# A change to a kernel

A Trainium2 kernel in raw Bass. Each change is traced through the code before it is run; then its result is given, and at the end why.

## The inputs

From the reference program:

~~~python
kernel_name = 'mk_sandwich_d1_jaxref_r4_2e5e98'
~~~

The reference program's inputs, by name, type and shape:

~~~text
L0_attn_hidden: float32 [8, 512, 256]
L0_attn_norm1_w: float32 [256]
L0_attn_norm2_w: float32 [256]
L0_attn_g_wq: float32 [256, 256]
L0_attn_g_kv_down: float32 [256, 64]
L0_attn_g_k_up: float32 [64, 64]
L0_attn_g_v_up: float32 [64, 64]
L0_attn_g_wo: float32 [256, 256]
L0_attn_l_wq: float32 [256, 256]
L0_attn_l_wk: float32 [256, 64]
L0_attn_l_wv: float32 [256, 64]
L0_attn_l_wo: float32 [256, 256]
L0_ffn_gate_w: float32 [256, 8]
L0_ffn_w1: float32 [8, 256, 1024]
L0_ffn_w2: float32 [8, 1024, 256]
L0_ffn_w3: float32 [8, 256, 1024]
~~~

## The kernel

This version passes the check below. Parts that the changes do not touch are left out, as marked.

~~~python
from contextlib import ExitStack
import concourse.bass as bass
from concourse import mybir
import numpy as np
F32 = mybir.dt.float32
F32R = mybir.dt.float32r
BF16 = mybir.dt.bfloat16
U32 = mybir.dt.uint32
I32 = mybir.dt.int32
ALU = mybir.AluOpType
ACT = mybir.ActivationFunctionType
AX = mybir.AxisListType
P = 128
B, S, D = 8, 512, 256
H, KVH, HD, LAT = 16, 4, 16, 64
WIN = 64
E, F = 8, 1024
TT = S // P
DH = D // P
HPG = H // KVH
NQK = (H + KVH) * HD
NPROJ = NQK + KVH * HD
# ... lines 23 to 26 left out
UNROLL = 3
SPARE = UNROLL + 1
ROWS = E * REG + SPARE * MT
XW = D + 4
WGT, TOKEN, SECOND = D, D + 2, D + 3
# ... lines 32 to 37 left out
for _name, _n in (("ident", P), ("before", P), ("ones", P), ("maskB0", P), ("maskA", P), ("maskB1", P), ("maskC", P),
                  ("cos0", TT * HD), ("sin0", TT * HD), ("cos1", TT * HD), ("sin1", TT * HD),
                  ("expert", E), ("region", E), ("tile", NTILES + 2), ("place", TT), ("lane", MT // P), ("dump", MT // P)):
# ... lines 41 to 45 left out
ITEMS = ([(0, b) for b in range(4)] + [x for b in range(4, B) for x in ((1, b - 4), (0, b))]
         + [(1, b) for b in range(B - 4, B)])
NK = len(ITEMS)
ITEM = {item: k for k, item in enumerate(ITEMS)}
HALVES = range(-2, NK + 1)
HRING, VRING, NPR = 6, 3, 3
# ... lines 52 to 56 left out
CHUNK0 = [sum(KVH * CPG[l] for l, _ in ITEMS[:k]) for k in range(NK + 1)]
def steps(k):
    return KVH * CPG[ITEMS[max(k, 0)][0] if k < NK else 1]
def after(k, s, kts):
    out = []
    for i in (k - 1, k):
        if 0 <= i < NK:
            l, past = ITEMS[i][0], s + (steps(i) if i < k else 0)
            for g in range(KVH):
                for kt in kts:
                    last = CPG[l] * g + LAST[l][kt]
                    if last + 2 - last % 2 == past:
                        out.append((i, g, kt))
    return out
PARTS = (2, 0, 1)
WIDE = dict(norm=(1, 3, 4, 6), parts=(1, 2, 4), split=(2, 3, 5), out=(4, 6), turn=7, turned=8,
            project=(9, 11, 13, 15), rope=(10, 12, 14, 16), qk=(18, 19), x=15)
# ... lines 74 to 80 stand in the diff
    return [i for i, at in enumerate(places(k)[name]) if at == s and 0 <= k + 1 < NK]
FLOW = ("load", "stats0", "rstd0", "shift", "ff", "x1", "stats1", "store", "rstd1", "f", "f_turn0", "f_turn1",
        "f_turned0", "f_turned1", "logits", "picks", "ranks", "slots")
def tail_flow(b):
    k, n = 2 * b + 5, 2 * b + 6
    at = [(k, 0), (k, 7), (k, 8), (k, 9), (k, 10), (k, 12), (k, 13), (k, 14), (k, 14), (k, 15), (k, 17), (k, 17),
          (k, 18), (k, 18), (k, 19), (n, 0), (n + 1, 1), (n + 1, 3)]
    if b == 3:
        at[16:] = [(n + 1, 8), (n + 1, 9)]
    if b > 3:
        k, n = b + 9, b + 10
        at = [(k, 0), (k, 5), (k, 6), (k, 7), (k, 7), (k, 8), (k, 9), (k, 10), (k, 10), (k, 11), (n, 1), (n, 1),
              (n, 2), (n, 2), (n, 3), (n, 4), (n, 6), (n, 8)]
    if n == NK:
        at[14:] = [(n, 3), (n, 4), (n, 4), (n, 4)]
    if k == NK:
        at = [(k, s) for s in (5, 5, 5, 5, 5, 5, 5, 6, 6, 6, 7, 7, 7, 7, 8, 8, 10, 10)]
# ... lines 98 to 101 left out
def bank_table():
# ... lines 103 to 107 left out
    for k in HALVES:
        at = places(k)
        for s in range(steps(k)):
            if k + 2 < NK and s == at["turn"]:
                for f in range(DH):
                    use(("turn", k + 2, f))
            for i in parts_at("parts", k, s):
                use(("parts", k + 1, PARTS[i]))
# ... lines 116 to 119 left out
            for f in range(DH):
# ... lines 121 to 130 left out
def load_quarter(eng, A, dram, e, q):
    c, n = slice(HP * q, HP * (q + 1)), slice(HP // P * q, HP // P * (q + 1))
    for w in ("w1", "w3"):
        eng.dma_start(A["raw_" + w][:, :, c], dram[w][bass.ds(e * D, D), c].rearrange("(a p) n -> p a n", p=P)
# ... lines 135 to 137 left out
class Steps:
    def __init__(self, eng, sem, per_batch, b):
        self.eng, self.sem, self.per_batch = eng, sem, per_batch
        self.base, self.n = b * per_batch, 0
# ... lines 142 to 146 left out
    def settle(self):
        self.eng.wait_ge(self.sem, self.base + self.n)
# ... lines 149 to 152 left out
def tile_table(nc, dve, A, sb, done):
# ... lines 154 to 170 left out
    def K(name):
        at, n = CONST[name]
        return const[:, at:at + n]
# ... lines 174 to 179 left out
    no = K("expert")
    did(v.tensor_tensor(upto[:, :, :], spread(no[:, 0:1], [[1, E], [0, E]]), spread(no[:, 0:1], [[0, E], [1, E]]),
                        ALU.is_ge))
    did(v.tensor_tensor(upto[:, :, :], upto[:, :, :], spread(nt[:, 0:1], [[0, E], [1, E]]), ALU.mult))
    did(v.tensor_reduce(ends[:, :], upto[:, :, :], AX.X, ALU.add))
    tile_no = K("tile")
    did(v.tensor_tensor(past[:, :, :], spread(tile_no[:, 0:1], [[1, NT1], [0, E]]),
                        spread(ends[:, 0:1], [[0, NT1], [1, E]]), ALU.is_ge))
    did(v.tensor_tensor(of_past[:, :, :], past[:, :, :], spread(nt[:, 0:1], [[0, NT1], [1, E]]), ALU.mult))
# ... lines 189 to 191 left out
    did(v.tensor_scalar(row_f[:, :], row_f[:, :], float(MT), None, ALU.mult))
    did(v.scalar_tensor_tensor(row_f[:, :], expert_f[:, :], float(REG), row_f[:, :], ALU.mult, ALU.add))
    did(v.tensor_copy(row_i[:, :], row_f[:, :]))
    did(v.tensor_tensor(own_f[:, :, :], spread(row_f[:, 0:1], [[1, NT1], [0, MT // P]]),
                        spread(K("lane")[:, 0:1], [[0, NT1], [1, MT // P]]), ALU.add))
    did(v.tensor_scalar(live_f[:, :], expert_f[:, :], float(E), None, ALU.is_lt))
    did(v.tensor_copy(live_i[:, :], live_f[:, :]))
    at = SURE * UNROLL
# ... lines 200 to 208 left out
def attend(nc, A, dram):
    with ExitStack() as ctx:
        def sb(name, shape, dt=F32):
            return ctx.enter_context(nc.sbuf_tensor(name, shape, dt))
        def pb(name, shape, dt=F32):
            return ctx.enter_context(nc.psum_tensor(name, shape, dt))
        def sem(name):
            return ctx.enter_context(nc.semaphore(name))
        const, eps_ln, eps_rms = A["const"], A["eps_ln"], A["eps_rms"]
        counts = A["counts"]
        def K(name, rows=P):
            at, n = CONST[name]
            return const[0:rows, at:at + n]
        ident = K("ident")
        before_b = sb("before_b", [P, P], BF16)
        ones_b = sb("ones_b", [P, P], BF16)
        zeros_b = sb("zeros_b", [P, 32], BF16)
        W = [sb(f"W{l}", [P, DH, NPROJ]) for l in range(2)]
        WO = [sb(f"WO{l}", [P, KVH // 2, D]) for l in range(2)]
        gate = sb("gate", [P, DH, E])
        normw = sb("normw", [P, 2, DH])
        down = sb("down", [P, DH, LAT])
        up = sb("up", [LAT, 2 * KVH * HD])
        downT = sb("downT", [LAT, DH, P])
        Hs = sb("Hs", [P, HRING, TT, D])
        xT = sb("xT", [P, DH, S])
# ... lines 235 to 237 left out
        SS = sb("SS", [P, TT, H + KVH])
        RL = sb("RL", [P, TT, H + KVH])
        RS = sb("RS", [P, TT, H + KVH])
        hl_q = sb("hl_q", [P, 2, 2, S], F32R)
        hl_k = sb("hl_k", [KVH * HD, 2, S], F32R)
        QS = A["QS"]
        KS = sb("KS", [P, KVH, 5, S], F32R)
        VA = [sb(f"VA{n}", [P, TT, KVH, 2 * HD]) for n in range(VRING)]
# ... lines 246 to 249 left out
        OT = [sb(f"OT{n}", [P, KVH // 2, S]) for n in range(2)]
# ... lines 251 to 256 left out
        Xres = sb("Xres", [P, TT, D])
        Ff = sb("Ff", [P, 2, TT, XW])
        bias2 = sb("bias2", [P, TT])
        FT = sb("FT", [P, DH, S])
# ... lines 261 to 273 left out
        diff, expd, den = (sb(n, [P, TT]) for n in ("diff", "expd", "den"))
        token2 = sb("token2", [P, TT])
        slot_f = sb("slot_f", [P, TT, 2])
        pad_i = sb("pad_i", [P, E], I32)
        base = sb("base", [P, E])
        SC = [pb(f"SC{n}", [P, 1024]) for n in range(2)]
        OP = pb("OP", [P, 512])
        PR = [pb(f"PR{n}", [P, 512]) for n in range(NPR)]
        q_stack = [nc.dram_tensor(f"q_stack{n}", [2, 2, HD, 2 * HPG, S], F32, kind="Internal").ap()
                   for n in range(2)]
        k_stack = [nc.dram_tensor(f"k_stack{n}", [KVH, 2, HD, 2, S], F32, kind="Internal").ap()
                   for n in range(2)]
        two = range(2)
        wts_in, wo_in = sem("wts_in"), sem("wo_in")
        pads_set, pads_filled, spare_filled = sem("pads_set"), sem("pads_filled"), sem("spare_filled")
        ups_in, nw_in = sem("ups_in"), sem("nw_in")
        setup_v, setup_g, setup_a, setup_pe = sem("setup_v"), sem("setup_g"), sem("setup_a"), sem("setup_pe")
        x_in = sem("x_in")
        norm_v, tail_v, table_v = sem("norm_v"), sem("tail_v"), sem("table_v")
        var_ready = [sem(f"var_ready{l}") for l in two]
        ln_done = [sem(f"ln_done{l}") for l in two]
        rstd_ready = [sem(f"rstd_ready{l}") for l in two]
        h_ready = sem("h_ready")
        pr_full = [sem(f"pr_full{n}") for n in range(NPR)]
        pr_freed = [sem(f"pr_freed{n}") for n in range(NPR)]
        squared, summed, rot_ready = sem("squared"), sem("summed"), sem("rot_ready")
        qk_ln, qk_rstd, qk_ready = sem("qk_ln"), sem("qk_rstd"), sem("qk_ready")
        hi_done = sem("hi_done")
        unstacked = [sem(f"unstacked{n}") for n in range(3)]
        k_stacked = [sem(f"k_stacked{g}") for g in range(KVH)]
        q_stacked = [sem(f"q_stacked{g}") for g in range(KVH)]
        scored, exped, pv_done = sem("scored"), sem("exped"), sem("pv_done")
        op_read, sums_inv, scaled, ot_done = sem("op_read"), sem("sums_inv"), sem("scaled"), sem("ot_done")
        xres_in = sem("xres_in")
        var2_ready, ln2_done, rstd2_ready = sem("var2_ready"), sem("ln2_done"), sem("rstd2_ready")
        x1_ready, x1_out, f_ready = sem("x1_ready"), sem("x1_out"), sem("f_ready")
# ... lines 310 to 319 left out
        def freed(key):
            n, at = BANK[key]
            return pr_freed[n], at + 1
        def open_bank(pe, key):
            n, at = BANK[key]
            if at > 0:
                pe.wait_ge(pr_freed[n], at)
            return PR[n]
        def done(ins, key):
            ins.then_inc(pr_full[BANK[key][0]], 1)
        def release(ins, key):
            ins.then_inc(pr_freed[BANK[key][0]], 1)
        def bank(key):
            return PR[BANK[key][0]]
        @block.sync
        def _(sp):
            def load_x(b):
                if b >= HRING:
                    sp.wait_ge(ff_ready, b - HRING + 1)
                sp.dma_start(Hs[:, b % HRING, :, :], dram["x"][b * S:(b + 1) * S, :].rearrange("(t p) n -> p t n", p=P)
                             ).then_inc(x_in, 16)
            load_x(0)
            sp.dma_start(const[:, :], dram["const"]).then_inc(A["const_in"], 16)
            for l, w in enumerate(("norm1_w", "norm2_w")):
                sp.dma_start(normw[:, l, :], dram[w].rearrange("(a p) -> p a", p=P),
                             allow_slow_non_contiguous=True).then_inc(nw_in, 16)
            sp.dma_start(down[:, :, :], dram["g_kv_down"].rearrange("(a p) n -> p a n", p=P)).then_inc(ups_in, 16)
            sp.dma_start(up[:, 0:KVH * HD], dram["g_k_up"]).then_inc(ups_in, 16)
            sp.dma_start(up[:, KVH * HD:], dram["g_v_up"]).then_inc(ups_in, 16)
            sp.dma_start(W[0][:, :, 0:D], dram["g_wq"].rearrange("(a p) n -> p a n", p=P)).then_inc(wts_in, 16)
            for w, at in (("l_wq", 0), ("l_wk", D), ("l_wv", NQK)):
                v = dram[w].rearrange("(a p) n -> p a n", p=P)
                sp.dma_start(W[1][:, :, at:at + v.shape[2]], v).then_inc(wts_in, 16)
            sp.dma_start(gate[:, :, :], dram["gate_w"].rearrange("(a p) n -> p a n", p=P)).then_inc(wts_in, 16)
            for l, w in enumerate(("g_wo", "l_wo")):
                v = dram[w].rearrange("(m two h d) n -> h two d m n", two=2, h=HPG, d=HD)
                for h in range(HPG):
                    for n in range(2):
# ... lines 358 to 380 stand in the diff
                    sp.wait_ge(scored, CHUNK0[k - 1] + CPG[ITEMS[k - 1][0]] * (g + 1))
                sp.wait_ge(unstacked[2], 32 * (k + 1))
                ks = k_stack[r][g]
                sp.dma_start(KS[row:row + 64, g, first:first + 3, :].bitcast(F32),
                             bass.AP(ks.tensor, ks.offset, [[S, 4 * HD], [0, 3], [1, S]])).then_inc(k_stacked[g], 16)
                sp.wait_ge(unstacked[g // 2], 32 * (k + 1))
                q = q_stack[r][g // 2, 0, 0, HPG * (g % 2)]
                sp.dma_start(QS[row:row + 64, g, :].bitcast(F32),
                             bass.AP(q.tensor, q.offset, [[2 * HPG * S, 2 * HD], [0, 2], [1, HPG * S]])
                             ).then_inc(q_stacked[g], 16)
            def half(k):
                at = places(k)
                for s in range(steps(k)):
                    if s == 0 and 0 < k < NK:
                        load_stacks(k, KVH - 1)
                    if s == 0 and k == NK:
                        sp.wait_ge(scored, CHUNK0[NK])
                        for q in range(NQ):
                            load_quarter(sp, A, dram, 0, q)
                    for b in tails_at("load", k, s):
                        if b > 0:
                            sp.wait_ge(x1_out, b * 16)
                            sp.wait_ge(f_ready, b)
# ... lines 404 to 413 stand in the diff
                        for g in range(KVH - 1):
                            if s == max(CPG[ITEMS[k][0]] * (g + 1) + 1, at["split"][2]):
                                load_stacks(k + 1, g)
                    for b in tails_at("store", k, s):
                        sp.wait_ge(x1_ready, b + 1)
                        sp.dma_start(dram["x1"][b * S:(b + 1) * S, :].rearrange("(t p) n -> p t n", p=P),
                                     Xres[:, :, :]).then_inc(x1_out, 16)
            for k in HALVES:
                half(k)
            sp.wait_ge(pads_set, 3)
            sp.dma_start(dram["ys"].rearrange("(p m) n -> p m n", p=P), spread(pads[:, 0, 0:1], [[0, (DUMP + MT) // P], [1, D]])
                         ).then_inc(A["zeroed"], 16)
            for m in range(SPARE):
                at = E * REG + m * MT
# ... lines 428 to 446 left out
        def _(pool):
            nc.gpsimd.memset(pads[:, :, 0:TOKEN], 0.0).then_inc(pads_set, 1)
            nc.gpsimd.memset(pads[:, :, SECOND], -1.0).then_inc(pads_set, 1)
            pool.wait_ge(A["const_in"], 16)
            nc.gpsimd.tensor_copy(pads[:, :, TOKEN], K("dump")).then_inc(pads_set, 1)
            for va in VA:
                nc.gpsimd.memset(va[:, :, :, :], 1.0).then_inc(setup_g, 1)
            for g in range(KVH):
# ... lines 455 to 462 left out
            def half(k):
                at = places(k)
                for s in range(steps(k)):
                    if k + 2 < NK and s in at["rope"]:
                        t = at["rope"].index(s)
                        pool.wait_ge(*freed(("project", k + 2, t)))
# ... lines 469 to 474 left out
                                c = 2 * t + n
                                nc.gpsimd.indirect_dma_start(
                                    dram["xs"], bass.IndirectOffsetOnAxis(ap=slot_u[:, c:c + 1], axis=0),
                                    Ff[:, b % 2, t, :], None).then_inc(scattered, 16)
            for k in HALVES:
                half(k)
        @block.tensor
        def _(pe):
            mm, tr = nc.tensor.matmul, nc.tensor.transpose
            pe.wait_ge(A["const_in"], 16)
            pe.wait_ge(ups_in, 48)
            for a in range(DH):
                tr(PR[a][0:LAT, 0:P], down[:, a, :], ident).then_inc(setup_pe, 1)
            pe.wait_ge(setup_v, 1)
# ... lines 489 to 495 stand in the diff
                          spread(q, [[S, HPG], [1, 64]]), start=True, stop=True)
            def full_tile(k, g, out, kt, j):
                q = QS[:, g, j * P:j * P + 1]
                return mm(out, KS[:, g, 0, kt * P:(kt + 1) * P], spread(q, [[S, HPG], [1, P]]),
                          start=True, stop=True)
            def score_chunk(k, i):
                l, c = ITEMS[k][0], CHUNK0[k] + i
                g, i = divmod(i, CPG[l])
                if i == 0:
                    if k == 0:
                        pe.wait_ge(setup_a, g + 1)
                        pe.wait_ge(setup_g, VRING + 2 * g + 2)
                    pe.wait_ge(k_stacked[g], 16 * (k + 1))
                    pe.wait_ge(q_stacked[g], 16 * (k + 1))
                if c >= 2:
                    pe.wait_ge(exped, c - 1)
                bank = [SC[c % 2][:, 512 * n:512 * (n + 1)] for n in two]
                if l == 0:
                    for n in two:
# ... lines 515 to 542 left out
            def pv_unit(k, g, kt):
# ... lines 544 to 548 left out
                if kt == 0 and l == 1:
                    for h in range(HPG):
                        mm(OP[32 * h:32 * h + 32, :], zeros_b[:, :], spread(ones_b[:, 0:1], [[0, S]]),
# ... lines 552 to 557 left out
            def parts(k, n):
                key = ("parts", k, n)
                pe.wait_ge(qk_ready, 4 * (k + 1))
                pr, m = open_bank(pe, key), P if n < 2 else KVH * HD
# ... lines 562 to 564 left out
            def project_out(k, u):
# ... lines 566 to 570 left out
                for j in range(2):
                    for m in range(KVH // 2):
                        last = mm(pr[:, D * j:D * (j + 1)], OT[k % 2][:, m, (2 * u + j) * P:(2 * u + j + 1) * P],
                                  WO[l][:, m, :], start=(m == 0), stop=(m == KVH // 2 - 1))
                done(last, key)
            def turn(k, f):
                l, b = ITEMS[k]
                key = ("turn", k, f)
                if l == 0:
                    pe.wait_ge(h_ready, b + 1)
                else:
                    for u in two:
                        pe.wait_ge(*freed(("wo", ITEM[(0, b)], u)))
                pr = open_bank(pe, key)
                for t in range(TT):
                    last = tr(pr[:, t * P:(t + 1) * P], Hs[:, b % HRING, t, f * P:(f + 1) * P], ident)
# ... lines 587 to 592 stand in the diff
                for f in range(DH):
                    last = mm(pr[:, 0:NPROJ], xT[:, f, t * P:(t + 1) * P], W[l][:, f, :],
                              start=(f == 0), stop=(f == DH - 1))
                done(last, key)
            def turn_f(b, f):
                key = ("turn_f", b, f)
                pe.wait_ge(f_ready, b + 1)
                pr = open_bank(pe, key)
                for t in range(TT):
                    last = tr(pr[:, t * P:(t + 1) * P], Ff[:, b % 2, t, f * P:(f + 1) * P], ident)
                done(last, key)
            def logits(b):
                key = ("logits", b)
                for f in range(DH):
                    pe.wait_ge(*freed(("turn_f", b, f)))
                pr = open_bank(pe, key)
                for t in range(TT):
                    for f in range(DH):
                        last = mm(pr[:, t * E:(t + 1) * E], FT[:, f, t * P:(t + 1) * P],
                                  gate[:, f, :], start=(f == 0), stop=(f == DH - 1))
                done(last, key)
            def ranks(b):
# ... lines 615 to 617 left out
                for t in range(TT + 1):
                    out = pr[:, t * E:(t + 1) * E]
                    for s in range(min(t, TT)):
                        last = mm(out, ones_b[:, :], ohb[:, s, :], start=(s == 0), stop=(t == TT and s == TT - 1))
                    if t < TT:
                        last = mm(out, before_b[:, :], ohb[:, t, :], start=(t == 0), stop=True)
                done(last, key)
            def half(k):
                at = places(k)
                for s in range(steps(k)):
# ... lines 628 to 635 left out
                    if k + 2 < NK and s == at["turn"]:
                        for f in range(DH):
                            turn(k + 2, f)
                    for i in parts_at("parts", k, s):
                        parts(k + 1, PARTS[i])
# ... lines 641 to 644 left out
                    for f in range(DH):
# ... lines 646 to 654 left out
        def _(act):
            act.wait_ge(A["eps_set"], 2)
            nc.scalar.preload_act_table_set("natural_log_exp_and_others")
            act.wait_ge(A["const_in"], 16)
            for g in range(KVH):
# ... lines 660 to 663 left out
            def weights_free(k, g, i):
                l, before = ITEMS[k][0], 4 * (4 * k + g - 1)
# ... lines 666 to 668 left out
                if l == 0 and after_l == 0:
                    return before + (1, 1, 2, 3, 4)[i]
                if l == 0:
                    return before + (0, 0, 2, 2, 3)[i]
                return before + (2 if after_l == 0 else 0)
# ... lines 674 to 702 left out
            def split_parts(k, i, n):
                key = ("parts", k, n)
                if k > 0:
                    act.wait_ge(unstacked[n], 32 * k)
                act.wait_ge(*filled(key))
                o = hl_q[:, n, 0, :] if n < 2 else hl_k[:, 0, :]
                pr = bank(key)
                nc.scalar.activation(o, pr[:, :] if n < 2 else pr[0:KVH * HD, :], ACT.Copy).then_inc(hi_done, 1)
            def values(k, t):
# ... lines 712 to 721 left out
                nc.scalar.activation(VA[k % VRING][:, t, :, 0:HD], pr[:, NQK:NPROJ].rearrange("p (g d) -> p g d", g=KVH),
# ... lines 723 to 726 left out
            def half(k):
                at = places(k)
                for s in range(steps(k)):
                    if 0 <= k < NK:
                        exp_chunk(k, s)
                    if k + 2 < NK and s == at["turned"]:
                        for f in range(DH if at is not WIDE else 1):
# ... lines 734 to 736 left out
                    for i in parts_at("split", k, s):
                        split_parts(k + 1, i, PARTS[i])
                    if k + 2 < NK:
                        l, b = ITEMS[k + 2]
                        r = rr1[:, k % 2, :]
                        if l == 0 and s == at["norm"][1]:
                            rsqrt(rr0[:, :], lnv[:, :], mv[:, :, 1], eps_ln[:, :], 1.0,
                                  var_ready[0], 2 * b + 1, ln_done[0], 2 * b + 1, rstd_ready[0])
                        if l == 0 and s == at["norm"][3]:
                            rsqrt(r, lnv[:, :], vv[:, :], eps_rms[:, :], 1.0,
                                  var_ready[0], 2 * b + 2, ln_done[0], 2 * b + 2, rstd_ready[0])
                        if l == 1 and s == at["norm"][1]:
# ... lines 749 to 757 left out
                    for b in tails_at("ff", k, s):
# ... lines 759 to 761 left out
                        for t in range(TT):
                            last = nc.scalar.activation(Ff[:, b % 2, t, 0:D], Hs[:, b % HRING, t, :], ACT.Identity,
                                                        scale=rr2[:, t:t + 1], bias=bias2[:, t:t + 1])
                        last.then_inc(ff_ready, 1)
                    for b in tails_at("rstd1", k, s):
                        tail_rsqrt(2 * b + 2)
                    for b in tails_at("ranks", k, s):
                        act.wait_ge(weights_v, b + 1)
                        nc.scalar.activation(expd[:, :], diff[:, :], ACT.Exp).then_inc(weights_exp, 1)
                    for b in tails_at("f_turned0", k, s):
                        key = ("turn_f", b, 0)
                        act.wait_ge(*filled(key))
                        release(nc.scalar.activation(FT[:, 0, :], bank(key)[:, :], ACT.Copy), key)
            for k in HALVES:
                half(k)
        @block.vector
        def _(dve):
# ... lines 779 to 802 stand in the diff
                for t in range(TT):
                    last = v.bn_stats(mid[:, t, :], src[:, t, :])
                s.did(last)
                s.settle()
                for t in range(TT):
                    last = v.bn_aggr(out[:, t, :], mid[:, t, :])
                return last
            def norm_stats(k):
                l, b = ITEMS[k]
                if l == 0:
                    dve.wait_ge(x_in, 16 * (b + 1))
                    stats(Hs[:, b % HRING, :, :], ns, st, mv).then_inc(var_ready[0], 1)
                    return
                for u in two:
                    dve.wait_ge(*freed(("wo", ITEM[(0, b)], u)))
                ns.did(stats(Hs[:, b % HRING, :, :], ns, st, mv))
                ns.settle()
                ns.did(v.tensor_tensor(vv[:, :], mv[:, :, 0], mv[:, :, 0], ALU.mult))
                ns.settle()
                v.tensor_tensor(vv[:, :], vv[:, :], mv[:, :, 1], ALU.add).then_inc(var_ready[1], 1)
            def layer_norm_h(b):
                dve.wait_ge(rstd_ready[0], 2 * b + 1)
                ns.did(v.tensor_tensor(vv[:, :], mv[:, :, 1], rr0[:, :], ALU.mult))
                for t in range(TT):
                    h = Hs[:, b % HRING, t, :]
                    last = v.tensor_scalar(h, h, mv[:, t, 0:1], rr0[:, t:t + 1], ALU.subtract, ALU.mult)
# ... lines 829 to 834 stand in the diff
                if t >= 2:
                    dve.wait_ge(rot_ready, 4 * k + t - 1)
                pr = bank(key)
                tab = [CONST[f"{n}{l}"][0] + t * HD for n in ("cos", "sin")]
                heads = [[HD, H + KVH], [2, HD // 2], [1, 2]]
                over = [[0, H + KVH], [2, HD // 2], [1, 2]]
                v.tensor_tensor(R[:, t, :].rearrange("p (h i two) -> p h i two", i=HD // 2, two=2),
                                spread(pr[:, 0:NQK], heads), spread(const[:, tab[0]:tab[0] + 1], over), ALU.mult)
                swapped = spread(pr[:, 1:2], [[HD, H + KVH], [2, HD // 2], [-1, 2]])
                release(v.tensor_tensor(T2[:, t % 2, :].rearrange("p (h i two) -> p h i two", i=HD // 2, two=2),
                                        swapped, spread(const[:, tab[1]:tab[1] + 1], over), ALU.mult), key)
                v.tensor_reduce(SS[:, t, :], SQ[:, t % 2, :].rearrange("p (h d) -> p h d", d=HD), AX.X, ALU.add
                                ).then_inc(summed, 1)
            def qk_norm(k):
                dve.wait_ge(qk_rstd, k + 1)
                for t in range(TT):
                    dve.wait_ge(rot_ready, 4 * k + t + 1)
                    r = R[:, t, :].rearrange("p (h d) -> p h d", d=HD)
                    v.scalar_tensor_tensor(r, r, rr1[:, k % 2, t:t + 1], spread(RS[:, t, 0:1], [[1, H + KVH], [0, HD]]),
                                           ALU.mult, ALU.mult).then_inc(qk_ready, 1)
            def low_part(k, i, n):
                key = ("parts", k, n)
                dve.wait_ge(hi_done, 3 * k + i + 1)
                o, h = (hl_q[:, n, 1, :], hl_q[:, n, 0, :]) if n < 2 else (hl_k[:, 1, :], hl_k[:, 0, :])
                pr = bank(key)
                release(v.tensor_tensor(o, pr[:, :] if n < 2 else pr[0:KVH * HD, :], h.bitcast(F32), ALU.subtract), key)
            def normalise(k, g):
# ... lines 862 to 873 left out
                v.tensor_tensor(filled_, blocks[:, :, 0:HD], spread(inv[:, 0:1], [[1, S // 32], [0, HD]]),
                                ALU.mult).then_inc(scaled, 1)
# ... lines 876 to 878 left out
            def residual(k, u):
                b, key = ITEMS[k][1], ("wo", k, u)
                dve.wait_ge(*filled(key))
                h = Hs[:, b % HRING, 2 * u:2 * u + 2, :]
                release(v.tensor_tensor(h, h, bank(key)[:, :].rearrange("p (t n) -> p t n", t=2), ALU.add), key)
            def tail_1(b):
                for u in two:
                    dve.wait_ge(*freed(("wo", ITEM[(1, b)], u)))
                stats(Hs[:, b % HRING, :, :], ts, st2, mv2).then_inc(var2_ready, 1)
            def tail_2(b):
                dve.wait_ge(rstd2_ready, 2 * b + 1)
                v.scalar_tensor_tensor(bias2[:, :], mv2[:, :, 0], -1.0, rr2[:, :], ALU.mult, ALU.mult
                                       ).then_inc(shifted, 1)
            def tail_x1(b):
                dve.wait_ge(xres_in, 16 * (b + 1))
                dve.wait_ge(ff_ready, b + 1)
                v.tensor_tensor(Xres[:, :, :], Xres[:, :, :], Ff[:, b % 2, :, 0:D], ALU.add).then_inc(x1_ready, 1)
# ... lines 896 to 898 left out
            def tail_3(b):
                dve.wait_ge(rstd2_ready, 2 * b + 2)
                for t in range(TT):
                    last = v.tensor_scalar(Ff[:, b % 2, t, 0:D], Xres[:, t, :], mv2[:, t, 0:1], rr2[:, t:t + 1],
                                           ALU.subtract, ALU.mult)
# ... lines 904 to 908 left out
            def tail_5(b):
# ... lines 910 to 912 left out
                dve.wait_ge(*freed(key))
# ... lines 914 to 924 left out
                for n in range(2):
                    last = v.tensor_tensor(oh[:, n, :, :], spread(K("expert"), [[0, TT], [1, E]]),
# ... lines 927 to 930 left out
            def tail_6(b):
# ... lines 932 to 934 left out
                ts.did(v.tensor_tensor(pos[:, :, :], pr[:, 0:TT * E].rearrange("p (t e) -> p t e", t=TT),
                                       spread(base[:, 0:1], [[0, TT], [1, E]]), ALU.add))
                ts.settle()
                release(v.tensor_tensor(base[:, :], base[:, :], pr[:, TT * E:(TT + 1) * E], ALU.add), key)
                for n in range(2):
                    last = v.tensor_tensor(oh[:, n, :, :], oh[:, n, :, :], pos[:, :, :], ALU.mult)
# ... lines 941 to 946 left out
                v.tensor_copy(Ff[:, b % 2, :, TOKEN], token2[:, :])
# ... lines 948 to 953 left out
                ts.did(v.scalar_tensor_tensor(Ff[:, b % 2, :, WGT + 1], expd[:, :], 1.0, Ff[:, b % 2, :, WGT], ALU.subtract, ALU.mult))
# ... lines 955 to 957 left out
                ts.did(v.tensor_scalar(token2[:, :], token2[:, :], float(S), None, ALU.add))
                v.tensor_copy(slot_u[:, :], slot_f[:, :, :].rearrange("p t k -> p (t k)")).then_inc(slots_ready, 1)
            def half(k):
                at = places(k)
                for s in range(steps(k)):
                    for i, g, _ in after(k, s, (TT - 1,)):
                        normalise(i, g)
                    if k + 2 < NK and s == at["turned"]:
                        if at is WIDE:
                            key = ("turn", k + 2, 1)
                            dve.wait_ge(*filled(key))
                            release(v.tensor_copy(xT[:, 1, :], bank(key)[:, :]), key)
                    for i in parts_at("split", k, s):
                        low_part(k + 1, i, PARTS[i])
                    if 0 <= k - 1 < NK and s in at["out"]:
# ... lines 973 to 981 stand in the diff
                        if s == at["qk"][1]:
                            qk_norm(k + 2)
                    for name, step in (("stats0", tail_1), ("shift", tail_2), ("x1", tail_x1), ("stats1", tail_stats), ("f", tail_3), ("f_turned1", tail_4),
                                       ("picks", tail_5), ("slots", tail_6)):
                        for b in tails_at(name, k, s):
                            step(b)
            for k in HALVES:
                half(k)
            v.tensor_copy(pad_i[:, :], base[:, :]).then_inc(pads_ready, 1)
            v.tensor_tensor(counts[:, :], base[:, :], K("region"), ALU.subtract).then_inc(counts_ready, 1)
            dve.wait_ge(counts_ready, 1)
            tile_table(nc, dve, A, sb, table_v)
LP, RING = 3, 4
def experts(nc, A, dram):
    with ExitStack() as ctx:
        def sb(name, shape, dt=F32):
            return ctx.enter_context(nc.sbuf_tensor(name, shape, dt))
        def pb(name, shape, dt=F32):
            return ctx.enter_context(nc.psum_tensor(name, shape, dt))
        def sem(name):
            return ctx.enter_context(nc.semaphore(name))
        const = A["const"]
        def K(name):
            at, n = CONST[name]
            return const[:, at:at + n]
        ident = K("ident")
# ... lines 1008 to 1010 left out
        hi1, lo1 = sb("hi1", [P, DH, F], F32R), sb("lo1", [P, DH, F], F32R)
        hi3, lo3 = sb("hi3", [P, DH, F], F32R), sb("lo3", [P, DH, F], F32R)
        hi2, lo2 = sb("hi2", [P, FC, D], F32R), sb("lo2", [P, FC, D], F32R)
# ... lines 1014 to 1017 left out
        hx, lx = sb("hx", [P, UNROLL, DH, MT], F32R), sb("lx", [P, UNROLL, DH, MT], F32R)
# ... lines 1019 to 1021 left out
        ys = sb("ysb", [P, UNROLL, MT // P, D])
        HB = [pb(f"HB{n}", [P, 2 * MT]) for n in range(RING)]
        XB = pb("XB", [P, DH * MT])
        YB = [pb(f"YB{n}", [P, MT // P, D]) for n in range(UNROLL)]
        x_in = [sem(f"xg_in{n}") for n in range(UNROLL)]
# ... lines 1027 to 1060 left out
        def _(sp):
# ... lines 1062 to 1069 left out
            def load_x(j, r, s):
                if not (isinstance(r, int) and r == 0):
                    sp.wait_ge(x_psum, j - UNROLL + 1)
                    sp.wait_ge(dest_ready, j - UNROLL + 1)
                sp.sem_inc(passed, 1)
                at = sp.value_load(row_i[0:1, bass.ds(j, 1)], min_val=0, max_val=ROWS - MT)
                sp.dma_start(xg[:, s, :, :], dram["xs"][bass.ds(at, MT), :].rearrange("(m p) n -> p m n", p=P)
                             ).then_inc(x_in[s], 16)
            sp.wait_ge(A["scattered"], 16 * 2 * TT * B)
            load_x(0, 0, 0)
            load_x(1, 0, 1)
            sp.dma_start(A["x1"][:, :, :].rearrange("p (b t) n -> p b (t n)", t=TT),
                         dram["x1"].rearrange("(b p t) n -> p b (t n)", p=P, t=TT)).then_inc(x1_in, 16)
            def tile(j, r, s):
                ahead = (s + 2) % UNROLL
                load_x(j + 2, r if s == 0 else r + 1, ahead)
                load_weights(j + 1)
            j, r = tiles(sp, tile)
            for s in range(2):
                sp.wait_ge(x_in[s], 16 * (r + 2))
# ... lines 1090 to 1111 left out
        def _(pe):
            mm = nc.tensor.matmul
            def turn_x(j, r, s):
                pe.wait_ge(x_in[s], 16 * (r + 1))
                if not (isinstance(j, int) and j == 0):
                    pe.wait_ge(x_lo, j)
                for m in range(MT // P):
                    for a in range(DH):
# ... lines 1120 to 1122 left out
            def first(j, s, f):
# ... lines 1124 to 1130 left out
                for i, (hi, lo) in enumerate(((hi1, lo1), (hi3, lo3))):
                    out = HB[k][:, i * MT:(i + 1) * MT]
                    for a in range(DH):
                        for p, (w, x) in enumerate(((hi, hx), (hi, lx), (lo, hx))):
                            last = mm(out, w[:, a, c], x[:, s, a, :], start=(a == 0 and p == 0),
                                      stop=(a == DH - 1 and p == 2))
                last.then_inc(h_psum, 1)
            def second(j, s, f):
                n, k = FC * j + f, f % RING
                pe.wait_ge(h_lo, n + 1)
                for m in range(MT // P):
                    for p, (h, w) in enumerate(((hh, hi2), (hh, lo2), (lh, hi2))):
# ... lines 1143 to 1164 left out
        def _(act):
# ... lines 1166 to 1181 left out
            def x_high(j, s):
                act.wait_ge(x_psum, j + 1)
                nc.scalar.activation(hx[:, s, :, :], XB[:, :].rearrange("p (a n) -> p a n", a=DH), ACT.Copy
# ... lines 1185 to 1213 left out
        def _(dve):
# ... lines 1215 to 1228 left out
            def x_low(j, s):
                dve.wait_ge(x_hi, j + 1)
                v.tensor_tensor(lx[:, s, :, :], XB[:, :].rearrange("p (a n) -> p a n", a=DH),
                                hx[:, s, :, :].bitcast(F32), ALU.subtract).then_inc(x_lo, 1)
            def places(j, r, s):
                dve.wait_ge(x_in[s], 16 * (r + 1))
# ... lines 1235 to 1240 left out
                steps.did(v.tensor_tensor(second_f[:, :], second_f[:, :], xg[:, s, :, WGT + 1], ALU.mult))
# ... lines 1242 to 1248 left out
            def tile(j, r, s):
                for f in range(FC):
# ... lines 1251 to 1257 left out
                    v.tensor_tensor(prod[:, k, :], gate_s[:, k, :], HB[k][:, MT:2 * MT], ALU.mult).then_inc(gated, 1)
# ... lines 1259 to 1267 left out
def combine(nc, A, dram):
    with ExitStack() as ctx:
        def sb(name, shape, dt=F32):
            return ctx.enter_context(nc.sbuf_tensor(name, shape, dt))
        def sem(name):
            return ctx.enter_context(nc.semaphore(name))
        eps_ln, x1 = A["eps_ln"], A["x1"]
        RB = 4
        z = sb("got", [P, RB, TT, D])
        res = sb("res", [P, RB, TT, D])
# ... lines 1278 to 1298 left out
        def _(act):
# ... lines 1300 to 1306 left out
            def norm(b):
# ... lines 1308 to 1320 left out
            for b in range(B):
                rstd(b)
                if b > 0:
                    norm(b - 1)
                if b > 1:
                    store(b - 2)
            norm(B - 1)
# ... lines 1328 to 1332 left out
        def _(dve):
            v = nc.vector
            s = Steps(dve, chain, B, 0)
            def shifts(b):
                n = b % RB
                dve.wait_ge(rstd_ready, b + 1)
                v.scalar_tensor_tensor(shift[:, n, :], mv[:, n, :, 0], -1.0, rr[:, n, :], ALU.mult, ALU.mult
# ... lines 1340 to 1363 left out
def sandwich(nc, dram, out):
    for name, rows, cols in (("x1", NTOK, D), ("xs", ROWS, XW), ("ys", DUMP + MT, D)):
        dram[name] = nc.dram_tensor(name, [rows, cols], F32, kind="Internal").ap()
    dram["out"] = out
    with ExitStack() as ctx:
        def sb(name, shape, dt=F32):
            return ctx.enter_context(nc.sbuf_tensor(name, shape, dt))
        with nc.sbuf_tensor("QS", [P, KVH, HPG * S], F32R) as QS:
            pass
        raw = sb("raw", [P, KVH, HPG * S])
        A = {"const": sb("const", [P, NCONST]), "eps_ln": sb("eps_ln", [P, 1]), "eps_rms": sb("eps_rms", [P, 1]),
# ... lines 1375 to 1380 left out
             "table_ready": ctx.enter_context(nc.semaphore("table_ready")),
             "QS": QS,
             "raw_in": [ctx.enter_context(nc.semaphore(f"raw_in{q}")) for q in range(NQ)],
             "scattered": ctx.enter_context(nc.semaphore("scattered")),
             "zeroed": ctx.enter_context(nc.semaphore("zeroed")),
             "const_in": ctx.enter_context(nc.semaphore("const_in")),
             "eps_set": ctx.enter_context(nc.semaphore("eps_set"))}
        for n, w in enumerate(("w1", "w3", "w2")):
            A["raw_" + w] = raw[:, n, :].rearrange("p (a n) -> p a n", n=D if w == "w2" else F)
        attend(nc, A, dram)
        A["x1"], A["x1_in"] = sb("x1s", [P, B * TT, D]), ctx.enter_context(nc.semaphore("x1_in"))
        experts(nc, A, dram)
        combine(nc, A, dram)
def constants():
    c = np.zeros((P, NCONST), np.float32)
    def put(name, x):
        at, n = CONST[name]
# ... lines 1398 to 1400 left out
    put("before", (r[:, None] < r[None, :]).astype(np.float32))
    put("ones", 1.0)
    key = r[None, :]
    for name, at, window in (("maskB0", 64, S), ("maskA", 0, S), ("maskB1", 64, WIN), ("maskC", 128, WIN)):
        query = r[:, None] % 64 + at
        put(name, np.where((query >= key) & (query - key < window), 0.0, NEG))
    for l, turn in enumerate((1e6, 1e4)):
# ... lines 1408 to 1414 left out
    put("region", np.arange(E)[None, :] * REG)
    put("tile", np.arange(NTILES + 2)[None, :])
    put("place", np.arange(TT)[None, :] * P + r[:, None])
# ... lines 1418 to 1421 left out
def kernel(**inputs):
# ... lines 1423 to 1425 left out
    arrays = {"x": _np.asarray(inputs["L0_attn_hidden"]).reshape(NTOK, D), "const": constants()}
# ... lines 1427 to 1429 left out
    for n in ("w1", "w3"):
        arrays[n] = _np.asarray(inputs["L0_ffn_" + n]).reshape(E * D, F)
    arrays["w2"] = _np.asarray(inputs["L0_ffn_w2"]).reshape(E * F, D)
# ... lines 1433 to 1435 left out
    out = nc.dram_tensor("out_0", (NTOK, D), F32, kind="ExternalOutput").ap()
    sandwich(nc, dram, out)
    r = _run(nc, [{f"in_{n}": a for n, a in arrays.items()}], core_ids=[0])
    return r.results[0]["out_0"].reshape(B, S, D)
~~~

## The check

Each version is built for the chip and then run in the instruction-level simulator with its race detector on. The run must end, and the outputs must be finite and agree with the reference within bounds. A version can fail by a data race, a semaphore race, a deadlock, NaN or inf, wrong values, a read of memory that it has not written, or a refusal by the build. The simulator fills memory that was never written with NaN and refuses most reads of bytes that still belong to an earlier tile.

## Change 1, to the kernel above

~~~diff
--- before.py
+++ after.py
@@ -74,7 +74,7 @@
 NARROW = dict(norm=(2, 4, 2, 4), parts=(0, 0, 1), split=(1, 1, 2), turn=2, turned=3,
               project=(4, 5, 6, 7), rope=(5, 6, 7, 8), out=(9, 10), qk=(10, 10), x=-1)
 ENDING = dict(NARROW, out=(2, 4))
-XLOADS = {-1: 2, 0: 3, 1: 4, 3: 5, 5: 6, 7: 7}
+XLOADS = {-1: 3, 0: 4, 1: 5, 5: 6, 7: 7}
 def places(k):
     return WIDE if steps(k) == 20 else NARROW if k <= 12 else ENDING
 def parts_at(name, k, s):
@@ -358,23 +358,27 @@
                         row = 32 * h + HD * n
                         sp.dma_start(WO[l][row:row + HD, :, :], v[h, n]).then_inc(wo_in, 16)
             load_x(1)
+            load_x(2)
+            def restack_part(k, i):
+                r, n = k % 2, PARTS[i]
+                sp.wait_ge(hi_done, 3 * k + i + 1)
+                sp.wait_ge(*freed(("parts", k, n)))
+                for part in two:
+                    if n < 2:
+                        sp.dma_start(q_stack[r][n, part].rearrange("d h s -> h d s"), hl_q[:, n, part, :].bitcast(F32)
+                                     ).then_inc(unstacked[n], 16)
+                    else:
+                        sp.dma_start(k_stack[r][:, part].rearrange("g d k s -> g d (k s)"),
+                                     hl_k[:, :, :].rearrange("p k s -> p (k s)").bitcast(F32)
+                                     ).then_inc(unstacked[n], 16)
             def restack(k):
                 r = k % 2
                 if k >= 2:
                     for g in range(KVH):
                         sp.wait_ge(k_stacked[g], 16 * (k - 1))
                         sp.wait_ge(q_stacked[g], 16 * (k - 1))
-                for i, n in enumerate(PARTS):
-                    sp.wait_ge(hi_done, 3 * k + i + 1)
-                    sp.wait_ge(*freed(("parts", k, n)))
-                    for part in two:
-                        if n < 2:
-                            sp.dma_start(q_stack[r][n, part].rearrange("d h s -> h d s"), hl_q[:, n, part, :].bitcast(F32)
-                                         ).then_inc(unstacked[n], 16)
-                        else:
-                            sp.dma_start(k_stack[r][:, part].rearrange("g d k s -> g d (k s)"),
-                                         hl_k[:, :, :].rearrange("p k s -> p (k s)").bitcast(F32)
-                                         ).then_inc(unstacked[n], 16)
+                for i in range(len(PARTS)):
+                    restack_part(k, i)
             def load_stacks(k, g):
                 r, row, first = k % 2, 64 * (g % 2), 2 * ITEMS[k][0]
                 if k > 0:
@@ -404,10 +408,14 @@
                         sp.dma_start(Xres[:, :, :], dram["x"][b * S:(b + 1) * S, :].rearrange("(t p) n -> p t n", p=P)
                                      ).then_inc(xres_in, 16)
                     if s == at["split"][2] and 0 <= k + 1 < NK:
-                        restack(k + 1)
-                        if k < 0:
-                            for g in range(KVH):
-                                load_stacks(0, g)
+                        if k >= 0:
+                            restack(k + 1)
+                        else:
+                            for i in range(len(PARTS)):
+                                restack_part(0, i)
+                                for g in range(2 * i - 2, 2 * i):
+                                    if g >= 0:
+                                        load_stacks(0, g)
                     if s == at["x"] and k in XLOADS:
                         load_x(XLOADS[k])
                     if 0 <= k < NK - 1:
@@ -489,7 +497,6 @@
             for a in range(DH):
                 mm(PR[2][:, P * a:P * (a + 1)], downT[:, a, :], up[:, :], start=True, stop=True
                    ).then_inc(setup_pe, 1)
-            pe.wait_ge(setup_v, 2)
             def block_of(k, g, out, at, stride, kt, off, version):
                 q = QS[:, g, kt * P + off:kt * P + off + 1]
                 return mm(spread(out[:, at:at + 1], [[stride, HPG], [1, 64]]), KS[:, g, version, kt * P:(kt + 1) * P],
@@ -587,6 +594,8 @@
                 done(last, key)
             def project(k, t):
                 l, key = ITEMS[k][0], ("project", k, t)
+                if k == 0 and t == 0:
+                    pe.wait_ge(setup_v, 2)
                 for f in range(DH):
                     pe.wait_ge(*freed(("turn", k, f)))
                 pr = open_bank(pe, key)
@@ -779,24 +788,6 @@
             v = nc.vector
             v.memset(eps_ln[:, :], EPS_LN).then_inc(A["eps_set"], 1)
             v.memset(eps_rms[:, :], EPS_RMS).then_inc(A["eps_set"], 1)
-            dve.wait_ge(A["const_in"], 16)
-            for o, i in ((before_b, "before"), (ones_b, "ones")):
-                v.tensor_copy(o[:, :], K(i))
-            v.memset(zeros_b[:, :], 0.0)
-            v.tensor_copy(base[:, :], K("region"))
-            v.tensor_copy(token2[:, :], K("place"))
-            dve.wait_ge(setup_pe, DH)
-            v.tensor_copy(downT[:, 0, :], PR[0][0:LAT, 0:P])
-            v.tensor_copy(downT[:, 1, :], PR[1][0:LAT, 0:P]).then_inc(setup_v, 1)
-            dve.wait_ge(nw_in, 32)
-            dve.wait_ge(wts_in, 16 * 5)
-            dve.wait_ge(setup_pe, 2 * DH)
-            for a in range(DH):
-                v.tensor_scalar(W[0][:, a, 0:D], W[0][:, a, 0:D], normw[:, 0, a:a + 1], None, ALU.mult)
-                v.tensor_scalar(W[0][:, a, D:NPROJ], PR[2][:, P * a:P * (a + 1)], normw[:, 0, a:a + 1], None, ALU.mult)
-            for a in range(DH):
-                last = v.tensor_scalar(W[1][:, a, :], W[1][:, a, :], normw[:, 1, a:a + 1], None, ALU.mult)
-            last.then_inc(setup_v, 1)
             ns = Steps(dve, norm_v, 1 << 20, 0)
             ts = Steps(dve, tail_v, 1 << 20, 0)
             def stats(src, s, mid, out):
@@ -829,6 +820,26 @@
                 last.then_inc(h_ready, 1)
                 ns.settle()
                 v.tensor_tensor(vv[:, :], vv[:, :], rr0[:, :], ALU.mult).then_inc(var_ready[0], 1)
+            norm_stats(0)
+            dve.wait_ge(A["const_in"], 16)
+            for o, i in ((before_b, "before"), (ones_b, "ones")):
+                v.tensor_copy(o[:, :], K(i))
+            v.memset(zeros_b[:, :], 0.0)
+            v.tensor_copy(base[:, :], K("region"))
+            v.tensor_copy(token2[:, :], K("place"))
+            dve.wait_ge(setup_pe, DH)
+            v.tensor_copy(downT[:, 0, :], PR[0][0:LAT, 0:P])
+            v.tensor_copy(downT[:, 1, :], PR[1][0:LAT, 0:P]).then_inc(setup_v, 1)
+            layer_norm_h(0)
+            dve.wait_ge(nw_in, 32)
+            dve.wait_ge(wts_in, 16 * 5)
+            dve.wait_ge(setup_pe, 2 * DH)
+            for a in range(DH):
+                v.tensor_scalar(W[0][:, a, 0:D], W[0][:, a, 0:D], normw[:, 0, a:a + 1], None, ALU.mult)
+                v.tensor_scalar(W[0][:, a, D:NPROJ], PR[2][:, P * a:P * (a + 1)], normw[:, 0, a:a + 1], None, ALU.mult)
+            for a in range(DH):
+                last = v.tensor_scalar(W[1][:, a, :], W[1][:, a, :], normw[:, 1, a:a + 1], None, ALU.mult)
+            last.then_inc(setup_v, 1)
             def rope(k, t):
                 l, key = ITEMS[k][0], ("project", k, t)
                 dve.wait_ge(squared, 4 * k + t + 1)
@@ -973,9 +984,9 @@
                         residual(k - 1, at["out"].index(s))
                     if k + 2 < NK:
                         l, b = ITEMS[k + 2]
-                        if s == at["norm"][0]:
+                        if s == at["norm"][0] and k + 2 > 0:
                             norm_stats(k + 2)
-                        if l == 0 and s == at["norm"][2]:
+                        if l == 0 and s == at["norm"][2] and k + 2 > 0:
                             layer_norm_h(b)
                         if s in at["rope"]:
                             rope(k + 2, at["rope"].index(s))
~~~

### Trace

1. The hunks, in order.
 - `XLOADS`: batches 3, 4, 5 are now loaded in halves -1, 0, 1. Entry 3 is gone, 5 and 7 stay. Touches `Hs` slots 3 to 5 and `x_in`.
 - SP prologue: `load_x(2)` is added after `load_x(1)`. Touches `Hs` slot 2 and `x_in`.
 - SP: the body of `restack` becomes `restack_part(k, i)`. Touches `q_stack`, `k_stack`, `hl_q`, `hl_k`, `unstacked`.
 - SP half: for k = -1, `restack_part(0, i)` is interleaved with `load_stacks(0, g)`. Touches `KS`, `QS`, `k_stacked`, `q_stacked`.
 - PE prologue: `pe.wait_ge(setup_v, 2)` is removed, and put into `project` at k = 0, t = 0. Touches `PR`, `W`.
 - DVE prologue: the setup block moves below the definition of `layer_norm_h`, with `norm_stats(0)` before it and `layer_norm_h(0)` inside it.
 - DVE half: the norm calls are skipped for item 0.

2. Are all batches still loaded once, in order, before use? The sequence is now 0, 1, 2 in the prologue, then 3 (k=-1), 4 (k=0), 5 (k=1), 6 (k=5), 7 (k=7). `ITEMS` starts (0,0),(0,1),(0,2),(0,3),(1,0),(0,4),(1,1),(0,5), so k = 0, 1, 5, 7 all have l = 0. Halves -1 and -2 use `ITEMS[0]`. These are the `WIDE` halves with `x=15`; no key lands on a half where `x=-1`. Norm consumers: batch 2 is item 2, in half 0 at s=1. Batch 3 is item 3, in half 1, loaded in half -1. Batch 4 is item 5, in half 3, loaded in half 0. Batch 5 is item 7, in half 5, loaded in half 1. Each load precedes its use.

3. Does an early load overwrite a live slot? `HRING` is 6, so batches 0 to 5 take slots 0 to 5, each for the first time. Batches 6 and 7 still meet `if b >= HRING: sp.wait_ge(ff_ready, b - HRING + 1)`, with values 1 and 2, at their old places. No slot is reused early.

4. `x_in` is one semaphore for all loads. Can the wait `16 * (b + 1)` now be met by another load? Loads 1 and 2 are issued back to back, and `norm_stats(1)` waits for 32. The Trainium skill's DMA page warns that two DMAs in flight on one semaphore can fill each other's count, because engines finish independently. So on silicon the 32 could mix parts of loads 0, 1 and 2.
 The check has to be weighed too. In the version before, `load_x(0)` and `load_x(1)` were already issued with no SP wait in between, while `norm_stats(0)` waited for 16. That is the same shape, one load ahead of the awaited one, on the same queue, and the detector accepted it. Formerly load 2 came after `restack(0)`, whose `freed` waits put it behind `norm_stats(1)`; that ordering is now lost for loads 2 to 5. The hazard therefore grows in number but not in kind. It does not close by the page; it remains a small risk of B or C.

5. `restack_part` for k = -1. `PARTS` is (2, 0, 1).
 - i=0: waits `hi_done` 1 and the bank of part 2, issues two DMAs (32 on `unstacked[2]`); g ranges over -2, -1, so no load.
 - i=1: part 0, 32 on `unstacked[0]`, then g = 0, 1.
 - i=2: part 1, 32 on `unstacked[1]`, then g = 2, 3.
 `load_stacks(0, g)` waits `unstacked[2]` 32 and `unstacked[g // 2]` 32; g // 2 is 0 for 0, 1 and 1 for 2, 3. Each awaited part has been issued earlier on SP. The full 32 needs both DMAs, so no mixture passes.

6. Does SP sitting in `load_stacks(0, 0)` before part 1 block anyone in a ring? It waits only on DMAs already issued. ACT's `split_parts(0, …)` skips its `unstacked` wait as `k > 0` is false, and DVE's `low_part` waits only for `hi_done`. Part 1 proceeds without SP. For k >= 0 `restack(k + 1)` has the same waits as before, including `k_stacked`/`q_stacked` under its own `if k >= 2`. No cycle.

7. DVE prologue by hand. `eps_set` reaches 2; `norm_stats(0)` waits `x_in` 16 from SP's first DMA, then gives `var_ready[0]` = 1. Then come `const_in`, the small copies, `setup_pe` 2, the `downT` copies, and `setup_v` = 1. `layer_norm_h(0)` waits `rstd_ready[0]` 1. ACT supplies that in half -2 at s = `norm[1]` = 3, on `var_ready[0], 2 * b + 1` = 1. Ahead of it ACT has `eps_set`, `const_in` and a loop over g whose body is left out. The printed ACT lines there need nothing of DVE's later setup, and ACT's split, exp and turned work does not fall before s=3 of half -2.
 PE needs only `setup_v` 1 to issue its two matmuls into `PR[2]`, giving `setup_pe` 4. So DVE's later `setup_pe, 2 * DH` is met independently. No cycle.

8. Names and counts on DVE. `ns`, `ts`, `stats`, `norm_stats`, `layer_norm_h` are all defined before the first call. `ns` counts `norm_v` in emission order, which is still program order. `layer_norm_h(0)` gives `h_ready` 1 and `var_ready[0]` 2; ACT takes the 2 at s=6. The guards `k + 2 > 0` drop precisely the half -2 calls, so neither semaphore counts twice. `mv` is read after the `rstd_ready` wait, which follows ACT's wait on `var_ready`; that also orders the same-engine read after write.

9. The removed PE wait: which banks did it protect? `PR[0]` and `PR[1]` are read by DVE into `downT`, and PE still waits `setup_v` 1 after those copies before anything else. `PR[2]` is read while scaling `W[0]`, up to `setup_v` 2. PE can now run `turn(0, 0)` and `turn(0, 1)` after `h_ready` 1, while DVE reads `PR[2]`. Could a turn land in `PR[2]`? A bank with `at` = 0 has no wait in `open_bank`. The assignment inside `use` is left out. The printed order makes the two turns of item 0 the first two uses, in half -2 at s=7, and the first project the third, at s=9. With three banks in turn order that is 0, 1, 2. Only a different, unseen assignment would collide.

10. Project 0. `if k == 0 and t == 0: pe.wait_ge(setup_v, 2)` precedes `open_bank` and the matmuls, so `PR[2]` has been read and both `W` are scaled. It cannot hang: DVE reaches the increment before its half -2. Moreover project waits for `freed(("turn", 0, 1))`, released by DVE's copy after the whole setup. Later projects follow on PE in order.

11. Other readers of the moved block: `zeros_b` and `ones_b` are read in `pv_unit` at l = 1, `before_b` and `ones_b` in `ranks`, both on PE after project 0 and its wait. `base` and `token2` are written on DVE before the tails. `K(...)` reads remain behind `const_in`; `norm_stats(0)`, moved ahead of it, reads no constant. Nothing unwritten is read.

12. Legality: no new tensor, shape or instruction form appears; the operands are the old ones at the same partitions. No space changes.

13. Weighing: the riskiest new access is the early turn beside DVE's read of `PR[2]`, kept off by the first two bank uses and, for project, by the moved `setup_v` wait. The shared `x_in` is the remaining doubt, of a kind the accepted version already had. The forecast is that the version runs and gives the same values.

Verdict before the run: it passes the check (chance of passing: 86 in 100).

### Result

The version failed with a semaphore race.

~~~text
SemaphoreRace: SP (I-80) increments semaphore 120:x_in from 16 to 32 and is not ordered after DVE (I-6986)'s wait for it >= 16, which can be met by SP (I-52) (incremented it to 16) and also by this update: on hardware the wait may pass after either.
~~~

## Trying a fix

Step 4 of the trace found this: one `x_in` for all loads. Here I-52 is `load_x(0)`, I-80 `load_x(1)`, and I-6986 the hoisted `norm_stats(0)` waiting for 16. The same slip holds between the wait for 32 and `load_x(2)`, and 48 and `load_x(3)`. One semaphore per `Hs` slot separates them.

~~~diff
--- before.py
+++ after.py
@@ -289,5 +289,5 @@
         ups_in, nw_in = sem("ups_in"), sem("nw_in")
         setup_v, setup_g, setup_a, setup_pe = sem("setup_v"), sem("setup_g"), sem("setup_a"), sem("setup_pe")
-        x_in = sem("x_in")
+        x_in = [sem(f"x_in{n}") for n in range(HRING)]
         norm_v, tail_v, table_v = sem("norm_v"), sem("tail_v"), sem("table_v")
         var_ready = [sem(f"var_ready{l}") for l in two]
@@ -338,5 +338,5 @@
                     sp.wait_ge(ff_ready, b - HRING + 1)
                 sp.dma_start(Hs[:, b % HRING, :, :], dram["x"][b * S:(b + 1) * S, :].rearrange("(t p) n -> p t n", p=P)
-                             ).then_inc(x_in, 16)
+                             ).then_inc(x_in[b % HRING], 16)
             load_x(0)
             sp.dma_start(const[:, :], dram["const"]).then_inc(A["const_in"], 16)
@@ -802,5 +802,5 @@
                 l, b = ITEMS[k]
                 if l == 0:
-                    dve.wait_ge(x_in, 16 * (b + 1))
+                    dve.wait_ge(x_in[b % HRING], 16 * (b // HRING + 1))
                     stats(Hs[:, b % HRING, :, :], ns, st, mv).then_inc(var_ready[0], 1)
                     return
~~~

Slots 0 to 5 each get their own count of 16. Batches 6 and 7 raise slots 0 and 1 to 32, and their loads follow `ff_ready`, hence the earlier waits, so no wait can be met by another load. Five more semaphores should fit. What remains is a use of `x_in` on a left-out line, or a second fault behind this one, such as an unseen bank assignment putting an early turn in `PR[2]`. Chance of passing: 85 in 100.

The patched version passed the check.

The pass confirms that the unordered adds to one `x_in` were the fault, and that the new array fits and no left-out line needed the old name; the patched version was not run on a chip. The patch cures the fault: a wait now counts only loads of its own slot. It adds no wait and gives up no early load. The run shows no race on `PR[2]`, though the bank assignment stays unprinted.

## Why change 1 failed

A load's increment that a wait did not count is safe only when it is ordered after the wait or after the increments counted, unless earlier waits on the same engine already covered the awaited load. The Trainium skill's DMA page warns that two DMAs in flight can fill each other's count. Formerly DVE passed `const_in`, `nw_in` and `wts_in` first, and likely these covered load 0. On a chip the mixed count could let DVE read stale `Hs`.

The trace in hindsight. Step 4 found the pair and the page's warning, then let it go: "That is the same shape, one load ahead of the awaited one, on the same queue, and the detector accepted it." The assumption was that acceptance covered the same wait. Step 7 itself lists `norm_stats(0)` ahead of `const_in`; the diff's removed lines show that DVE formerly passed `wts_in` at `16 * 5` and `nw_in` at 32 before any `x_in` wait. Listing what DVE had already waited for would have shown the difference. Step 4's "grows in number but not in kind" and step 13's "of a kind the accepted version already had" are therefore false. Step 4 also saw that loads 2 to 5 lost their order behind DVE's norm waits, and weighed that only as a small risk. Steps 3 and 7 hold, and the patched version rests on both.

To carry over. When a wait on a semaphore shared by several DMA loads moves earlier, or loads are issued further ahead, list which earlier waits on the same engine already covered the awaited load. If none remains and a later load's increment is ordered neither after the wait nor after the increments that it counts, give each in-flight slot its own semaphore, or order the later load.
